# A change to a kernel

A Trainium2 kernel in raw Bass. Each change is traced through the code before it is run; then its result is given, and at the end why.

## The inputs

From the reference program:

~~~python
kernel_name = 'mk_adaln_attn_ffn_d2_seqx_r8_00ec2e'
~~~

The reference program's inputs, by name, type and shape:

~~~text
x: float32 [4, 256, 256]
fside_BxSxS_0: float32 [4, 256, 256]
cond_512: float32 [4, 64]
L0_cond_w: float32 [256]
L0_cond_u: float32 [256]
L0_attn_Wq: float32 [256, 256]
L0_attn_bq: float32 [256]
L0_attn_Wk: float32 [256, 256]
L0_attn_bk: float32 [256]
L0_attn_Wv: float32 [256, 256]
L0_attn_bv: float32 [256]
L0_attn_Wo: float32 [256, 256]
L0_attn_bo: float32 [256]
L0_cond2_w: float32 [256]
L0_cond2_u: float32 [256]
L0_ffn_W1: float32 [1024, 256]
L0_ffn_b1: float32 [1024]
L0_ffn_W2: float32 [256, 1024]
L0_ffn_b2: float32 [256]
L1_cond_w: float32 [256]
L1_cond_u: float32 [256]
L1_attn_Wq: float32 [256, 256]
L1_attn_Wk: float32 [256, 256]
L1_attn_Wv: float32 [256, 256]
L1_attn_Wb: float32 [256, 16]
L1_attn_bb: float32 [16]
L1_attn_Wo: float32 [256, 256]
L1_cond2_w: float32 [256]
L1_cond2_u: float32 [256]
L1_ffn_wg: float32 [256, 8]
L1_ffn_fc1_w: float32 [8, 256, 1024]
L1_ffn_fc1_b: float32 [8, 1024]
L1_ffn_fc2_w: float32 [8, 1024, 256]
L1_ffn_fc2_b: float32 [8, 256]
~~~

## The kernel

This version passes the check below. Parts that the changes do not touch are left out, as marked.

~~~python
from contextlib import ExitStack
import numpy as np
import concourse.bass as bass
from concourse import mybir
F32 = mybir.dt.float32
F32R = mybir.dt.float32r
BF16 = mybir.dt.bfloat16
I32 = mybir.dt.int32
ALU = mybir.AluOpType
ACT = mybir.ActivationFunctionType
AX = mybir.AxisListType
P = 128
B, T, D = 4, 256, 256
N = B * T
CT = D // P
H = 16
HD = D // H
HALF = HD // 2
QT = T // P
VW = HD + 1
NW = 2
NV = 3
GH = 4
NG = H // GH
NGS = (H // GH, 3 * H // GH)
HID = 1024
MT = HID // P
E = 8
CAP = 2 * N // E
TD = 64
NT = N // P
BLK = 32
NB = P // BLK
NS = T // BLK
HQ = 4
Q4 = H // HQ
QP = Q4 // 2
KG = 9
KP = 8
NK = 3
VB = Q4 * HD + Q4
RUNS_Q = ((0, 1), (0, 2), (1, 3), (0, 1))
RUNS_K = ((0, 2), (0, 2), (0, 1), (2, 3))
SROWS = sum(hi - lo for lo, hi in RUNS_Q) * HD
MROWS = SROWS + 2
MASKED = -1e30
NO_KEY = 1e20
TWO_BF16_ONES = float(np.array([0x3F803F80], np.uint32).view(np.float32)[0])
EXP30 = float(np.exp(np.float32(30.0)))
ROUND = 12582912.0
QMAX = 7.0
THRESHOLD = 0.05
SCORE_SCALE = 1.0 / HD ** 0.5
PRODUCTS = ((0, 0), (0, 1), (1, 0))
RINGS = {
    ("proj", 0): ("big", ("act", "dve")), ("proj", 1): ("mid", ("dve",)), ("vproj", None): ("mid", ("act", "dve")),
    ("scores", 0): ("big", ("dve",)), ("scores", 1): ("mid", ("dve",)),
    ("probs", 0): ("big", ("act",)), ("probs", 1): ("mid", ("act",)),
    ("kscores", None): ("mid", ("act",)), ("kdiag", None): ("mid", ("act",)), ("kprobs", None): ("mid", ("act",)),
    ("pv", 0): ("big", ("act",)), ("pv", 1): ("mid", ("act",)),
    ("otr", 0): ("big", ("dve",)), ("otr", 1): ("mid", ("dve",)),
    ("oT", 0): ("big", ("act",)), ("oT", 1): ("mid", ("act",)),
    ("wo", 0): ("big", ("dve",)), ("wo", 1): ("mid", ("dve",)),
    ("fc1", None): ("big", ("act",)), ("fc2", None): ("big", ("act",)),
    ("count", None): ("mid", ("act",)), ("ytok", None): ("mid", ("act",)), ("xtok", None): ("mid", ("act",)), ("dispT", None): ("small", ("dve",)),
    ("up", None): ("duo", ("dve",)), ("down", None): ("rest", ("dve",)),
    ("max", None): ("small", ("act",)), ("kmax", None): ("small", ("act",)),
    ("solve", None): ("small", ("dve",)),
    ("route", None): ("mid", ("dve",)), ("rank", None): ("small", ("dve",)),
    ("slots", None): ("small", ("dve",)), ("gates", None): ("small", ("dve",)),
}
BANKS = {"big": ((0, 1, 2), (3, 4, 5)), "mid": ((0,), (1,), (2,), (3,)), "small": ((6,), (7,)),
         "duo": ((0, 1), (3, 4)), "rest": ((2,), (5,))}
def ring_of(step):
    if (step[0], None) in RINGS:
        return RINGS[step[0], None]
    return RINGS.get((step[0], step[1] if len(step) > 1 else None))
def group_blocks(g):
    return (7,) if g < 2 else ((0, 6), (1, 5), (2, 4))[g // 2 - 1] if g < 8 else (3,)
def group_heads(g):
    return (0, Q4) if g == 8 else (g % 2 * QP, g % 2 * QP + QP)
def later_blocks(g):
    return ((0,), (1, 6), (2, 5), (3, 4))[g // 2]
def score_heads(j):
    t, r = divmod(j, 3)
    return (4 * t, 4 * t + 4) if r == 2 else (4 * t + 2 * r, 4 * t + 2 * r + 2)
def spread(chain, ahead):
    o = []
    for i, unit in enumerate(chain):
        o += [unit] + ahead[i * len(ahead) // len(chain):(i + 1) * len(ahead) // len(chain)]
    return o
def first_layer():
    units = [(0, 2), (1, 0), (0, 3), (1, 1), (2, 0), (2, 1), (1, 2), (3, 0), (2, 2), (1, 3), (3, 1), (2, 3), (3, 2), (3, 3)]
    stream = [("wkv", *units[0])]
    for i, unit in enumerate(units):
        stream += [("wkv", *units[i + 1])] if i + 1 < len(units) else []
        stream += [("back", *unit), ("weigh", *unit)]
    stream = iter(stream)
    order, vector = [], []
    def both(*steps):
        order.extend(steps)
        vector.extend(steps)
    def others(*steps):
        order.extend(steps)
    def vec(*steps):
        vector.extend(steps)
    def recur(n=1):
        for _ in range(n):
            step = next(stream)
            both(step)
            if step[0] == "wkv":
                both(("scale", *step[1:]))
    both(("keys", 0), ("values", 0), ("wkv", 0, 0), ("scale", 0, 0), ("keys", 1), ("back", 0, 0), ("weigh", 0, 0), ("gate", 0, 0))
    both(("values", 1), ("wkv", 0, 1), ("scale", 0, 1), ("back", 0, 1))
    others(("proj", 0, 0))
    vec(("proj", 0, 0))
    both(("largest", 0), ("split", 0, 0), ("weigh", 0, 1), ("gate", 0, 1), ("keys", 2), ("keys", 3), ("values", 2))
    recur(1)
    others(("proj", 0, 1))
    both(("values", 3), ("largest", 1))
    vec(("proj", 0, 1))
    both(("scores", 0, 0, 0), ("limit", 0), ("limit", 1))
    recur(1)
    both(("scores", 0, 0, 1), ("split", 0, 1), ("scores", 0, 0, 2))
    recur(1)
    both(("scores", 0, 0, 3), ("minus", 0, 0), ("max", 0, 0), ("ternary", 0))
    recur(1)
    for b in range(B):
        nxt, third, last = b + 1 < B, b + 2 < B, b - 1
        if third:
            both(("gate", 0, b + 2))
        both(("probs", 0, b, 0))
        if nxt:
            both(("scores", 0, b + 1, 0))
        if b:
            both(("oT", 0, last))
        recur()
        both(("probs", 0, b, 1))
        if nxt:
            both(("scores", 0, b + 1, 1))
        if third:
            others(("proj", 0, b + 2))
        if b:
            others(("wo", 0, last))
        recur()
        if third:
            vec(("proj", 0, b + 2))
        if b:
            vec(("wo", 0, last))
            both(("gate", 1, last))
        else:
            both(("ternary", 1))
        both(("probs", 0, b, 2))
        if nxt:
            both(("scores", 0, b + 1, 2))
        recur()
        both(("probs", 0, b, 3))
        if nxt:
            both(("scores", 0, b + 1, 3), ("minus", 0, b + 1))
        if b:
            others(("fc1", last, 0), ("fc1", last, 1))
        if nxt:
            others(("max", 0, b + 1))
        if third:
            both(("split", 0, b + 2))
        recur()
        recur()
        both(("pv", 0, b))
        if b == 0:
            both(("alpha", 0), ("alpha", 1))
        recur()
        if b:
            others(("fc2", last))
        others(("otr", 0, b))
        recur()
        if b:
            vec(("fc2", last))
        vec(("otr", 0, b))
        if b < B - 1:
            recur()
    last = B - 1
    both(("oT", 0, last))
    recur(2)
    both(("wo", 0, last), ("gate", 1, last))
    others(("fc1", last, 0), ("fc1", last, 1), ("fc2", last))
    for step in stream:
        both(step)
        if step[0] == "wkv":
            both(("scale", *step[1:]))
    vec(("fc2", last))
    both(("quant",))
    return order, vector
def make_order():
    def groups(kind, layer, b):
        n = {"kscores": KG, "kprobs": KP}.get(kind, NGS[layer])
        return [(kind, layer, b, j) for j in range(n)]
    o = first_layer()[0]
    def vproj(b):
        return [("vproj", b, 0), ("vproj", b, 1)]
    def pv(b):
        return [("pv", 1, b, 0), ("pv", 1, b, 1)]
    def otr(b):
        return [[("otr", 1, b, 0)], [("otr", 1, b, 1)]]
    def keys_then_queries(b):
        return [("proj", 1, b, 1), ("split", 1, b, 1), ("proj", 1, b, 0), ("split", 1, b, 0)]
    o += [("requant", 0), ("gate", 2, 0)] + keys_then_queries(0) + [("qload", 0)] + vproj(0) + [("requant", 1), ("gate", 2, 1)]
    o += keys_then_queries(1) + [("qload", 1)] + vproj(1) + [("requant", 2), ("requant", 3), ("gate", 2, 2)]
    o += groups("kscores", 1, 0) + [("kmax", 1, 0)] + groups("scores", 1, 0)[:6] + [("kdiag", 0, 0), ("kdiag", 0, 1), ("den", 0), ("blocks", 0)]
    o += groups("kprobs", 1, 0) + groups("scores", 1, 0)[6:] + [("minus", 1, 0), ("max", 1, 0)]
    o += groups("kscores", 1, 1) + [("kmax", 1, 1)] + keys_then_queries(2)
    o += [("kdiag", 1, 0), ("kdiag", 1, 1), ("den", 1), ("blocks", 1)] + groups("kprobs", 1, 1) + groups("probs", 1, 0) + [("qload", 2)] + vproj(2)
    def one_each(steps):
        return [[step] for step in steps]
    def queries(b):
        return one_each(groups("scores", 1, b)) + [[("minus", 1, b), ("max", 1, b)]]
    def out(b):
        return [[("oT", 1, b)], [("wo", 1, b), ("gate", 3, b)]]
    p1, p2, p3 = (one_each(groups("probs", 1, b)) for b in range(1, B))
    def inverted(b):
        return one_each(groups("kscores", 1, b)) + [[("kmax", 1, b)]], [[("kdiag", b, 0)], [("kdiag", b, 1), ("den", b), ("blocks", b)]]
    (k2, d2), (k3, d3) = inverted(2), inverted(3)
    ahead = [k2 + [[("gate", 2, 3)], [("proj", 1, 3, 1), ("split", 1, 3, 1)]] + d2 + [[("proj", 1, 3, 0), ("split", 1, 3, 0)]] + one_each(vproj(3))
             + queries(1),
             k3 + otr(0) + d3 + p1[:4] + [[("oT", 1, 0)]] + p1[4:8] + out(0)[1:] + p1[8:] + [[("qload", 3)]] + queries(2),
             otr(1) + p2[:4] + [[("oT", 1, 1)]] + p2[4:8] + out(1)[1:] + p2[8:]
             + queries(3),
             otr(2) + p3[:4] + [[("oT", 1, 2)]] + p3[4:8] + out(2)[1:] + p3[8:]]
    for b in range(B):
        solve = [[("inverse", b), ("solve", b, 0, 0), ("solve", b, 0, 1)]]
        for s in range(1, NS):
            solve += [[(kind, b, s - (kind == "update"), half) for half in range(2)] for kind in ("update", "solve")]
        o += sum(spread(solve, ahead[b]), [])
        if b + 2 < B:
            o += groups("kprobs", 1, b + 2)[:6]
        else:
            o += [("route", i) for i in range(B - 1) if b == B - 1] + [("count",)] * (b == B - 1)
        o += pv(b)
        if b + 2 < B:
            o += groups("kprobs", 1, b + 2)[6:]
    last = sum(out(B - 1), [])
    o += [("wfirst", 0, 0), ("otr", 1, B - 1, 0), ("otr", 1, B - 1, 1), ("wsplit", 0, 0), last[0], ("wfirst", 0, 1)] + last[1:]
    o += [("wfirst", 1, 0), ("wsplit", 0, 1), ("route", B - 1)] + [("ytok", i) for i in range(B)] + [("xtok", i) for i in range(B)]
    o += [("wfirst", 1, 1), ("choice", 0), ("choice", 1), ("rank", 0), ("rank", 1), ("onehot", 0), ("slots", 0), ("gather", 0)]
    o += [("wsplit", 1, 0), ("weights",), ("dispT", 0), ("gates", 0), ("up", 0, 0), ("onehot", 1), ("onehot", 2), ("slots", 1), ("gather", 1)]
    o += [("slots", 2), ("gather", 2), ("hsplit", 0, 0), ("up", 0, 1), ("wsplit", 1, 1), ("dispT", 1), ("onehot", 3), ("slots", 3)]
    for e in range(E - 2):
        o += [("hsplit", e, 1), ("wsplit", e + 2, 0), ("up", e + 1, 0), ("dispT", e + 2)]
        more = [("gather", e + 3)] if e + 3 < E else []
        o += more + [("hsplit", e + 1, 0), ("down", e, 0), ("down", e, 1)] + [("onehot", n) for n in range(e + 4, min(E, e + 5))]
        o += [("wsplit", e + 2, 1), ("up", e + 1, 1)] + [("slots", n) for n in range(e + 4, min(E, e + 5))]
    o += [("hsplit", E - 2, 1), ("up", E - 1, 0), ("hsplit", E - 1, 0), ("down", E - 2, 0), ("down", E - 2, 1), ("up", E - 1, 1),
          ("hsplit", E - 1, 1), ("down", E - 1, 0), ("down", E - 1, 1)]
    return o
ORDER = make_order()
def lag(order):
    o, held, solving = [], [], False
    for step in order:
        if step[0] == "den":
            o += held
            held = []
        chain = step[0] in ("inverse", "update", "solve", "den", "blocks")
        if step[0] == "inverse":
            solving = True
        if solving and not chain:
            if step[0:2] == ("gate", 2):
                o.append(step)
                continue
            if step[0] == "minus" or step[0] == "kscores" and step[3] == KG - 1:
                o += held + [step]
                held = []
                continue
# ... lines 272 to 279 left out
        if step[0] in ("update", "solve") and step[-1] == 1 or not solving:
# ... lines 281 to 283 left out
DVE_ORDER = lag(first_layer()[1] + ORDER[len(first_layer()[0]):])
assert all([s for s in DVE_ORDER if s[0] == k] == [s for s in ORDER if s[0] == k]
           for k in ("wkv", "weigh", "gate", "minus", "split"))
assert [s for s in DVE_ORDER if ring_of(s) and ring_of(s)[0] == "big" and "dve" in ring_of(s)[1]] == \
    [s for s in ORDER if ring_of(s) and ring_of(s)[0] == "big" and "dve" in ring_of(s)[1]]
def count_rings():
    seen = {r: 0 for r in BANKS}
    freed = {(r, s, e): 0 for r in BANKS for s in range(len(BANKS[r])) for e in ("act", "dve")}
    last = {}
    out = {}
    for step in ORDER:
# ... lines 295 to 298 left out
        n = seen[ring]
        slot = n % len(BANKS[ring])
        before = {}
        for bank in BANKS[ring][slot]:
            before.update(last.get(bank, {}))
        seen[ring] += 1
        after = {}
# ... lines 306 to 312 left out
USE = count_rings()
NUMBER = {}
for _step in ORDER:
    NUMBER[_step] = sum(1 for s in NUMBER if s[0] == _step[0])
CONSTS = {"ident": P, "tri": P, "ones": P, "cos": T, "sin": CT * T, "masks": 4 * P, "rev": E,
          "trash": 2 * NT}
CONST_W = sum(CONSTS.values())
CONST_AT = {}
# ... lines 321 to 324 left out
COLS = {"w": 4 * CT, "u": 4 * CT, "bq": CT, "bk": CT, "bo": CT, "b1": MT, "b2": CT, "fb1": E * MT}
COL_W = sum(COLS.values())
COL_AT = {}
# ... lines 328 to 331 left out
PARTS_W = 2 * 2 * (CT * HID + MT * D + MT * CAP + CT * CAP)
def program(nc, d):
    with ExitStack() as ctx:
        def sem(name):
            return ctx.enter_context(nc.semaphore(name))
        words = (nc.sbuf_usable_end - nc.sbuf_base) // 4 - 16
        with nc.sbuf_tensor("arena", [P, words], F32) as arena:
            pass
        ctx.enter_context(nc.sbuf_tensor("below_parts", [P, words - PARTS_W], F32))
        psum = ctx.enter_context(nc.psum_tensor("psum", [P, 8, 512], F32))
        top = [0]
        def take(n, at=None):
            if at is None:
                at, top[0] = top[0], top[0] + n
                assert top[0] <= words, (top[0], words)
            return arena[:, at:at + n]
        def v3(ap, a):
            return ap.rearrange("p (a b) -> p a b", a=a)
# ... lines 350 to 356 left out
        QK, KQ, QK_STRICT, KQ_STRICT = range(4)
# ... lines 358 to 365 left out
        G = [v3(take(CT * N), CT) for _ in range(2)]
# ... lines 367 to 387 left out
        otok = v3(take(QT * D), QT)
        oT = v3(take(CT * T), CT)
        mnegs = {k: take(QT * H) for k in ("max", "kmax")}
        mparts = {k: take(QT * H).bitcast(BF16) for k in ("max", "kmax")}
        mT = [take(P // 2).bitcast(BF16) for _ in range(2)]
        rec = take(QT * H)
# ... lines 394 to 419 left out
        def oraw(layer, b):
            return v3(oraw0 if layer == 0 else invT[b % 2], 4)
# ... lines 422 to 436 left out
        def parts_of(name, rows, n):
            return [[ctx.enter_context(nc.sbuf_tensor(f"{name}_{which}_parts{i}", [P, rows, n], F32R))
                     for which in ("first", "second")] for i in range(2)]
# ... lines 440 to 442 left out
        w_parts = [fc1_parts, parts_of("fc2", MT, D)]
        rows_order = [s for s in ORDER if s[0] in ("max", "kmax")]
        tern_flat = take(CT * HID, at=r1 + 4 * (H * T // 2))
        oraw0 = take(QT * H * 32, at=r1 + 5 * (H * T // 2))
# ... lines 447 to 449 left out
        def tern_tmp(i):
            return v3(tern_flat, (CT, MT)[i])
        def tern_junk(i):
            return v3(prob_flat[:, i * CT * HID:(i + 1) * CT * HID], (CT, MT)[i])
        def tern_part(i, k):
            return small[:, 8 + 3 * i + k:9 + 3 * i + k]
        def limit(i, k):
            return small[:, 24 + 2 * i + k:25 + 2 * i + k]
        def x_count(g, b):
            return (g - 1) * B + b + 1
        def stack_of(name, layer, b):
            return b % (NK if layer and name == "k" else 2)
        def stack_count(name, layer, b):
            loads = [(l, i) for l in range(layer + 1) for i in range(B) if (l, i) <= (layer, b) and (l or name != "kq")
                     and stack_of(name, l, i) == stack_of(name, layer, b)]
            return 16 * len(RUNS_Q) * len(loads)
        def row_count(name, layer, b):
            n = b // 2 + 1
            if layer and name == "q":
                n += B // 2
            return 16 * n * (1 if name == "q" else HQ)
        R = {}
        rt_at = [0]
        def ra(n):
            rt_at[0] += n
            return rt[:, rt_at[0] - n:rt_at[0]]
# ... lines 476 to 489 left out
        def big(slot, bank):
            return psum[:, 3 * slot + bank, :]
        def wide(slot):
            return psum[:, 3 * slot:3 * slot + 2, :]
        def bank_of(slot):
            return psum[:, slot, :]
        def one(layer, slot):
            return bank_of(slot) if layer else wide(slot)[:, 0, :]
        def heads_of(layer, slot, j):
            if layer:
                first, last = score_heads(j)
                n = last - first
                return [(n == QP, first, last, bank_of(slot).rearrange("p (h t) -> p h t", h=n))]
            return [(True, j * GH, (j + 1) * GH, wide(slot).rearrange("p a (h t) -> p (a h) t", h=2)),
                    (False, j * GH, (j + 1) * GH, big(slot, 2).rearrange("p (h t) -> p h t", h=GH))]
        def block_cols(slot, heads, most, n):
            at = 0 if n == most else heads * most
            return bank_of(slot)[:, at:at + heads * n].rearrange("p (q n) -> p q n", q=heads)
        def score_cols(slot, g, s):
            first, last = group_heads(g)
            return block_cols(slot, last - first, (group_blocks(g)[-1] + 1) * BLK, (s + 1) * BLK)
        def later_cols(slot, g, s):
            return block_cols(slot, QP, T - (later_blocks(g)[0] + 1) * BLK, T - (s + 1) * BLK)
        def acc(half):
            return psum[:, 4 + half, :].rearrange("p (q i) -> p q i", q=QP)
        def single(slot):
            return psum[:, 6 + slot, :]
# ... lines 517 to 522 left out
        ones_ready = sem("ones_rows_ready")
# ... lines 524 to 536 left out
        parts_ready = [sem(f"{n}_parts_ready") for n in ("q", "k")]
# ... lines 538 to 574 left out
        HALVES = [slice(i * H // 2, (i + 1) * H // 2) for i in range(2)]
        def bt(b):
            return slice(b * T, (b + 1) * T)
        def wait_done(eng, step, by):
            ring, slot, n, before, after = USE[step]
            eng.wait_ge(freed[ring, slot, by], after[by])
        def wait_pe(eng, step):
            eng.wait_ge(written[USE[step][0]], USE[step][2] + 1)
        Z_PER_B = 2 * (NS - 1)
        def z_count(b, s, half):
            return Z_PER_B * b + 2 * (s - 1) + half + 1
        def upd_count(b, s, half):
            return Z_PER_B * b + 2 * s + half + 1
        @block.sync
        def _(sp):
# ... lines 590 to 603 left out
            def load_half(e, i):
                if e >= NW:
                    sp.wait_ge(w_second[i], e - NW + 1)
                sp.dma_start(fcw[e % NW][i], d[("fc1", "fc2")[i]][e]).then_inc(w_loaded[e % NW], 16)
            def load_expert(e):
                for i in range(2):
                    load_half(e, i)
            def load_stack(name, layer, b, i, runs):
                at = stack_of(name, layer, b)
                rows = d["parts"][layer * B + b, i].rearrange("a c (e h) t -> (a c e) h t", h=H)
                r = 0
                for lo, hi in runs:
                    sp.dma_start(stack[name, at][r:r + (hi - lo) * HD, :, :], rows[lo * HD:hi * HD, :, :]
                                 ).then_inc(stacked[name, at], 16)
                    r += (hi - lo) * HD
            for step in ORDER:
                kind = step[0]
                if kind == "split":
                    layer, b = step[1:3]
                    n = layer * B + b
                    of = step[3:] or (1, 0)
                    for o in of:
                        sp.wait_ge(parts_ready[o], n + 1)
                        sp.dma_start(d["parts"][n, 1 - o].rearrange("a c p t -> p a c t"),
                                     part[:, o].rearrange("p a (c t) -> p a c t", c=CT)).then_inc(parts_stored[o], 16)
                    if 1 in of:
                        sp.wait_ge(parts_stored[1], 16 * (n + 1))
                        if layer == 0 and b >= 2:
                            wait_pe(sp, ("probs", 0, b - 2, NGS[0] - 1))
                        elif layer == 1:
                            wait_pe(sp, ("probs", 0, b + 2, NGS[0] - 1) if b < 2 else ("probs", 1, max(0, b - NK), NGS[1] - 1)
                                    if b >= NK else ("fc2", B - 1))
                        load_stack("k", layer, b, 0, RUNS_K)
                        if layer:
# ... lines 638 to 641 left out
                            elif b >= 2:
                                wait_pe(sp, ("kprobs", 1, b - 2, KP - 1))
                            load_stack("kq", layer, b, 0, RUNS_Q)
                    if layer == 0:
                        sp.wait_ge(parts_stored[0], 16 * (n + 1))
                        load_stack("q", layer, b, 1, RUNS_Q)
                elif kind == "qload":
                    b = step[1]
                    sp.wait_ge(parts_stored[0], 16 * (B + b + 1))
                    wait_pe(sp, ("probs", 0, b + 2, NGS[0] - 1) if b < 2 else ("probs", 1, b - 2, NGS[1] - 1))
                    load_stack("q", 1, b, 1, RUNS_Q)
                elif kind in ("max", "kmax"):
                    _, layer, b = step
                    name = "q" if kind == "max" else "kq"
# ... lines 656 to 678 left out
                elif kind == "pv" and step[1] == 1 and step[2] and step[3] == 0:
                    b = step[2]
                    wait_pe(sp, ("probs", 1, b, NGS[1] - 1))
                    if b == B - 1:
                        sp.wait_ge(w_loaded[0], 16)
                    for e, i in (((1, 1),), ((0, 0),), ((0, 1), (1, 0)))[b - 1]:
                        load_half(e, i)
                    if b == B - 1:
                        wait_pe(sp, ("vproj", B - 1, 1))
                        sp.dma_start(b2b, d["fb2"].rearrange("(o e) c -> o e c", o=1).to_broadcast([P, E, D])).then_inc(b2_loaded, 16)
                elif kind in ("ytok", "xtok"):
# ... lines 690 to 701 left out
        def _(pe):
            def acquire(step):
                ring, slot, n, before, after = USE[step]
                for key in before:
                    pe.wait_ge(freed[key], before[key])
                return slot
            def mm(out, lhsT, rhs, start=True, stop=True):
                return nc.tensor.matmul(out, lhsT, rhs, start=start, stop=stop)
            def wrote(step, ins):
                ins.then_inc(written[USE[step][0]], 1)
            count = {}
            for step in ORDER:
                kind = step[0]
                i = count.get(kind, 0)
                count[kind] = i + 1
                if kind == "proj":
                    layer, b = step[1:3]
                    g = 0 if layer == 0 else 2
                    pe.wait_ge(gated, NUMBER["gate", g, b] + 1)
                    if b == 0:
                        pe.wait_ge(loaded[f"att{layer}"], 16 * (5 if layer == 0 else 3))
# ... lines 723 to 731 left out
                        for t in range(QT):
                            for ci in range(CT):
                                tok = b * T + t * P
                                last = mm(big(slot, 2)[:, t * D:(t + 1) * D], y[:, ci, tok:tok + P], wv[:, ci, :],
                                          ci == 0, ci == CT - 1)
                    wrote(step, last)
                elif kind == "vproj":
                    _, b, a = step
                    if b == 0:
                        pe.wait_ge(loaded["wv1"], 32)
                    slot = acquire(step)
                    for s in range(a * NB, (a + 1) * NB):
                        for ci in range(CT):
                            tok = b * T + s * BLK
                            for hh in range(HQ):
                                out = bank_of(slot)[hh * BLK:(hh + 1) * BLK, (s % NB) * VB:(s % NB + 1) * VB]
                                last = mm(out, G[0][:, ci, tok:tok + BLK], wvb[:, ci, hh, :], ci == 0, ci == CT - 1)
                    wrote(step, last)
                elif kind == "kscores":
                    _, layer, b, g = step
                    if g == 0:
                        pe.wait_ge(stacked["kq", b % 2], stack_count("kq", layer, b))
                        pe.wait_ge(stacked["k", stack_of("k", layer, b)], stack_count("k", layer, b))
                    slot = acquire(step)
                    q_, k_ = stack["kq", b % 2], stack["k", stack_of("k", layer, b)]
                    mask = maskb[:, QK_STRICT, :]
                    blocks = group_blocks(g)
                    first, end = group_heads(g)
                    for s in blocks:
                        n = (s + 1) * BLK
                        for q in range(first, end):
                            for hh in range(HQ):
                                h = hh * Q4 + q
                                mm(score_cols(slot, g, s)[hh * BLK:(hh + 1) * BLK, q - first, :], q_[0:SROWS, h, s * BLK:(s + 1) * BLK],
                                   k_[0:SROWS, h, 0:n], s == blocks[0] and q == first, False)
                    for s in blocks:
                        n = (s + 1) * BLK
                        for hh in range(HQ):
                            rows = slice(hh * BLK, (hh + 1) * BLK)
                            last = mm(score_cols(slot, g, s)[rows, :, n - BLK:n], identb[:, rows],
                                      mask[:, rows].unsqueeze(1).to_broadcast([P, end - first, BLK]), False, s == blocks[-1])
                    wrote(step, last)
                elif kind == "kdiag":
                    _, b, a = step
                    pe.wait_ge(mrows["kq", b % 2], row_count("kq", 1, b))
                    if b == 0:
                        pe.wait_ge(ones_ready, NK)
                    slot = acquire(step)
                    q_, k_ = stack["kq", b % 2], stack["k", stack_of("k", 1, b)]
                    mask = maskb[:, KQ_STRICT, :]
                    for m in range(BLK // 2):
                        s, q = divmod(a * BLK // 2 + m, Q4)
                        for hh in range(HQ):
                            h = hh * Q4 + q
                            cols_ = slice(s * BLK, (s + 1) * BLK)
                            mm(bank_of(slot)[hh * BLK:(hh + 1) * BLK, m * BLK:(m + 1) * BLK], k_[0:MROWS, h, cols_],
                               q_[0:MROWS, h, cols_], m == 0, False)
                    for hh in range(HQ):
                        rows = slice(hh * BLK, (hh + 1) * BLK)
                        last = mm(bank_of(slot)[rows, :].rearrange("p (m i) -> p m i", i=BLK), identb[:, rows],
                                  mask[:, rows].unsqueeze(1).to_broadcast([P, BLK // 2, BLK]), False, True)
                    wrote(step, last)
                elif kind == "kprobs":
                    _, layer, b, g = step
                    slot = acquire(step)
                    q_, k_ = stack["kq", b % 2], stack["k", stack_of("k", layer, b)]
                    for s in later_blocks(g):
                        cols_ = later_cols(slot, g, s)
                        for q in range(g % 2 * QP, g % 2 * QP + QP):
                            for hh in range(HQ):
                                h = hh * Q4 + q
                                last = mm(cols_[hh * BLK:(hh + 1) * BLK, q % QP, :],
                                          k_[0:MROWS, h, s * BLK:(s + 1) * BLK], q_[0:MROWS, h, (s + 1) * BLK:T])
                    wrote(step, last)
                elif kind == "scores":
                    _, layer, b, j = step
                    par = b % 2
                    if j == 0:
                        pe.wait_ge(stacked["q", par], stack_count("q", layer, b))
                        pe.wait_ge(stacked["k", stack_of("k", layer, b)], stack_count("k", layer, b))
                        if i == 0:
                            pe.wait_ge(casts_ready, 4)
                    slot = acquire(step)
                    q_, k_ = stack["q", par], stack["k", stack_of("k", layer, b)]
                    mask = maskb[:, QK, :]
                    for late, first, end, out in heads_of(layer, slot, j):
                        rows, n = (slice(P, T), T) if late else (slice(0, P), P)
                        for h in range(first, end):
                            mm(out[:, h - first, :], q_[0:SROWS, h, rows], k_[0:SROWS, h, 0:n], layer == 0 or h == first, False)
                            if layer == 0:
                                last = mm(out[:, h - first, n - P:n], identb, mask, False, True)
                        if layer:
                            last = mm(out[:, :, n - P:n], identb, mask.unsqueeze(1).to_broadcast([P, end - first, P]), False, True)
                    wrote(step, last)
                elif kind in ("max", "kmax"):
                    n = rows_order.index(step)
                    pe.wait_ge(mparts_ready[kind], NUMBER[step] + 1)
                    slot = acquire(step)
                    out = single(slot)[:, 0:P // 2].bitcast(BF16)
                    wrote(step, nc.tensor.transpose(out[0:2 * QT * H, :], mparts[kind], identb))
                elif kind == "probs":
                    _, layer, b, j = step
                    par = b % 2
                    if j == 0:
                        pe.wait_ge(mrows["q", par], row_count("q", layer, b))
                        if b == 0:
                            pe.wait_ge(ones_ready, NK if layer else 2)
                    slot = acquire(step)
                    q_, k_ = stack["q", par], stack["k", stack_of("k", layer, b)]
# ... lines 841 to 850 left out
                elif kind == "pv":
                    layer, b = step[1:3]
                    wait_done(pe, ("probs", layer, b, NGS[layer] - 1), "act")
                    if layer == 0:
                        wait_done(pe, ("proj", 0, b), "dve")
                        val = vflat[b % NV]
                    else:
# ... lines 858 to 866 left out
                    wrote(step, last)
                elif kind == "otr":
                    layer, b = step[1:3]
                    wait_done(pe, ("pv", layer, b, 1) if layer else ("pv", 0, b), "act")
# ... lines 871 to 877 left out
                    wrote(step, last)
                elif kind == "oT":
                    _, layer, b = step
                    wait_done(pe, ("otr", 1, b, 1) if layer else ("otr", 0, b), "dve")
                    slot = acquire(step)
                    out = v3(one(layer, slot), CT)
# ... lines 884 to 888 left out
                elif kind == "wo":
                    _, layer, b = step
                    wait_done(pe, ("oT", layer, b), "act")
                    slot = acquire(step)
                    out = v3(one(layer, slot), CT)
                    for co in range(CT):
                        for ci in range(CT):
                            last = mm(out[:, co, :], wo[:, ci, co * P:(co + 1) * P], oT[:, ci, :],
                                      ci == 0, ci == CT - 1)
                    wrote(step, last)
                elif kind == "fc1":
                    _, b, half = step
                    if i == 0:
                        pe.wait_ge(tern_ready, 2)
                    pe.wait_ge(gated, NUMBER["gate", 1, b] + 1)
                    slot = acquire(step)
                    out = wide(slot).rearrange("p a (m t) -> p (a m) t", m=2)
# ... lines 906 to 920 left out
                elif kind == "update":
                    _, b, s, half = step
                    wait_done(pe, ("solve", b, s, half), "dve")
                    if s == 0:
                        wait_done(pe, ("kprobs", 1, b, KP - 1), "act")
                        if b == 0:
                            pe.wait_ge(pad_ready, 1)
# ... lines 928 to 935 left out
                elif kind == "solve":
                    _, b, s, half = step
                    if s == 0:
                        pe.wait_ge(invT_ready, b + 1)
                        wait_done(pe, ("vproj", b, 1), "act")
                    else:
                        pe.wait_ge(z_ready, z_count(b, s, half))
# ... lines 943 to 951 left out
                elif kind == "route":
                    b = step[1]
                    pe.wait_ge(gated, NUMBER["gate", 3, b] + 1)
                    pe.wait_ge(loaded["att1"], 16 * 4)
                    slot = acquire(step)
# ... lines 957 to 979 left out
                    def earlier(out, rows):
                        mm(out, trib, rows, True, False)
                        for t in range(NT - 1):
                            last = mm(out[:, t + 1:], onesb, rows[:, t:t + 1].to_broadcast([P, NT - 1 - t, E]), False, t == NT - 2)
                        return last
# ... lines 985 to 1049 left out
        def _(act):
            own = [0]
            def step_(ins):
                own[0] += 1
                ins.then_inc(act_own, 1)
            def settle():
                act.wait_ge(act_own, own[0])
            def filled(step):
                wait_pe(act, step)
                return USE[step][1]
            def give_back(step, ins):
                ins.then_inc(freed[USE[step][0], USE[step][1], "act"], 1)
            A = nc.scalar.activation
# ... lines 1063 to 1066 left out
            for step in ORDER:
# ... lines 1068 to 1109 left out
                elif kind == "proj" and step[1] == 0:
# ... lines 1111 to 1113 left out
                    if n:
                        for o in range(2):
                            act.wait_ge(parts_ready[o], n)
                            act.wait_ge(parts_stored[o], 16 * n)
                    for o, bias in ((0, col["bq"]), (1, col["bk"])):
# ... lines 1119 to 1187 left out
                elif kind == "pv":
                    layer, b = step[1:3]
                    slot = filled(step)
                    if layer == 0:
                        if b:
                            wait_pe(act, ("otr", 0, b - 1))
                    else:
                        wait_pe(act, ("solve", b, NS - 1, 1))
# ... lines 1196 to 1236 left out
                elif kind == "fc2":
                    b = step[1]
                    slot = filled(step)
                    if b:
                        wait_pe(act, ("pv", 0, b) if b < B - 1 else ("oT", 0, b))
                    for c in range(CT):
                        ins = A(ffn[b][:, c, :], big(slot, 0)[:, c * T:(c + 1) * T], ACT.Identity,
# ... lines 1244 to 1292 left out
        def _(dve):
            V = nc.vector
            own = [0]
            def st(ins):
                own[0] += 1
                ins.then_inc(dve_own, 1)
            def settle():
                dve.wait_ge(dve_own, own[0])
            def link(ins):
                st(ins)
                settle()
            def filled(step):
                wait_pe(dve, step)
                return USE[step][1]
            def give_back(step, ins):
                ins.then_inc(freed[USE[step][0], USE[step][1], "dve"], 1)
            def after_give_back(step):
                wait_done(dve, step, "dve")
            def r3(name, s=None):
                return v3(R[name] if s is None else R[name][s], NT)
            def e8(ap):
                return ap.unsqueeze(2).to_broadcast([P, NT, E])
# ... lines 1315 to 1330 left out
            for step in DVE_ORDER:
# ... lines 1332 to 1363 left out
                elif kind == "weigh":
# ... lines 1365 to 1377 left out
                    if c == 2:
                        wait_pe(dve, ("proj", 0, b))
                    elif c == 3:
                        wait_pe(dve, ("fc1", b, 1))
# ... lines 1382 to 1411 left out
                elif kind == "split":
# ... lines 1413 to 1419 left out
                    else:
                        of, o = (1, 0), slice(0, 2)
                        wait_done(dve, ("proj", layer, b), "act")
                    link(V.tensor_tensor(qf[:, o], qf[:, o], part[:, o, 0], ALU.subtract))
                    link(V.tensor_copy(part[:, o, 1], qf[:, o]))
                    for i in of:
                        V.tensor_tensor(part[:, i, 2], qf[:, i], part[:, i, 1], ALU.subtract).then_inc(parts_ready[i], 1)
                    for i in of:
                        dve.wait_ge(parts_ready[i], n + 1)
                elif kind == "kscores":
                    _, layer, b, g = step
# ... lines 1431 to 1440 left out
                    if g == 0 and b:
                        wait_pe(dve, ("kmax", 1, b - 1))
                        wait_done(dve, ("kscores", layer, b - 1, KG - 1), "act")
                    link(V.tensor_scalar_min(hi, mneg[:, ss, qs], NO_KEY))
                    link(V.scalar_tensor_tensor(out=lo, in0=mneg[:, ss, qs], scalar=NO_KEY, in1=hi, op0=ALU.min,
                                                op1=ALU.subtract))
                    V.tensor_tensor(nbias.rearrange("p (s q) -> p s q", q=Q4)[:, ss, qs], hi, lo, ALU.add).then_inc(nbias_ready, 1)
                    if g == KG - 1:
                        dve.wait_ge(nbias_ready, NUMBER[step] + 1)
                        V.nop().then_inc(mparts_ready["kmax"], 1)
                elif kind == "scores":
                    _, layer, b, j = step
# ... lines 1453 to 1569 left out
                elif kind == "den":
                    b = step[1]
                    wait_done(dve, ("kscores", 1, b, KG - 1), "act")
                    link(V.tensor_scalar_max(ncc[b], ncc[b], 1e-20))
                    link(V.reciprocal(ncc[b], ncc[b]))
                    link(V.scalar_tensor_tensor(out=ncc[b], in0=ncc[b], scalar=-1.0, in1=beta[b % 2], op0=ALU.mult,
                                                op1=ALU.mult))
                elif kind == "blocks":
                    b = step[1]
                    if b >= 2:
                        dve.wait_ge(inv_ready, b - 1)
                    wait_done(dve, ("kdiag", b, 1), "act")
                    st(V.transpose(cTs[b % 2], ncc[b]))
                    st(V.transpose(blkAs[b % 2].rearrange("p (i j) -> p i j", i=BLK), diag.rearrange("p (n i) -> p i n", i=BLK)))
                    settle()
                    V.nop().then_inc(blocks_ready, 1)
                elif kind == "inverse":
                    b = step[1]
                    dve.wait_ge(inv_ready, b + 1)
                    if b >= 2:
                        wait_pe(dve, ("otr", 1, b - 2, 1))
                    V.transpose(invT[b % 2].rearrange("p (n i) -> p i n", i=BLK),
                                blkX.rearrange("p (i j) -> p i j", i=BLK)).then_inc(invT_ready, 1)
# ... lines 1593 to 1687 left out
                elif kind == "weights":
# ... lines 1689 to 1691 left out
                    for i in range(2):
                        st(V.tensor_tensor(R["gate"][i], R["m"][i], R["rec"], ALU.mult))
                    settle()
                    st(V.tensor_tensor(r3("t1"), r3("oh", 0), e8(R["gate"][0]), ALU.mult))
                    link(V.tensor_tensor(r3("free"), r3("oh", 1), e8(R["gate"][1]), ALU.mult))
                    link(V.tensor_tensor(R["t1"], R["t1"], R["free"], ALU.add))
                    share, half = (R[k].rearrange("p (n s) -> p n s", s=2) for k in ("share", "half"))
# ... lines 1699 to 1743 left out
                elif kind == "down":
                    _, e, s = step
                    slot = filled(step)
                    dve.wait_ge(bias_ready, 2 * e + s + 1)
                    row = eo[e % 2][:, s, :]
                    settle()
                    ins = V.scalar_tensor_tensor(out=row, in0=big(slot, 2)[:, 0:D], scalar=slot_gate[:, 2 * e + s:2 * e + s + 1],
                                                 in1=row, op0=ALU.mult, op1=ALU.add)
                    give_back(step, ins)
        @block.gpsimd
        def _(pool):
            own = [0]
            def link(ins):
                own[0] += 1
                ins.then_inc(pool_own, 1)
                pool.wait_ge(pool_own, own[0])
            RED = bass.bass_isa.ReduceOp
            G_ = nc.gpsimd
            def ones_rows(par):
                two = stack["k", par][SROWS:MROWS, :, :].rearrange("p h t -> p (h t)").bitcast(F32)
                G_.memset(two, TWO_BF16_ONES).then_inc(ones_ready, 1)
                pool.wait_ge(ones_ready, par + 1)
            ones_rows(0)
            ones_rows(1)
            for flat in vflat + [uflat]:
                G_.memset(flat, 1.0).then_inc(aug_ready, 1)
            for step in ORDER:
                kind = step[0]
                if kind == "largest":
                    i = step[1]
                    pool.wait_ge(tern_in, i + 1)
                    G_.partition_all_reduce(small[:, 34 + i:35 + i], small[:, 32 + i:33 + i], P, RED.max
                                            ).then_inc(tern_max, 1)
                    pool.wait_ge(tern_max, i + 1)
                elif kind == "ternary":
                    i = step[1]
                    pool.wait_ge(tern_above, 2 * (i + 1))
                    pool.wait_ge(tern_abs, i + 1)
                    G_.partition_all_reduce(small[:, 16 + 3 * i:19 + 3 * i], small[:, 8 + 3 * i:11 + 3 * i], P, RED.add
                                            ).then_inc(tern_sum, 1)
                    pool.wait_ge(tern_sum, i + 1)
                elif kind == "quant":
                    pool.wait_ge(amax_in, 1)
                    G_.partition_all_reduce(small[:, 65:66], small[:, 64:65], P, RED.max).then_inc(amax_out, 1)
                    pool.wait_ge(amax_out, 1)
                elif kind == "qload" and step[1] == 0:
                    pool.wait_ge(parts_ready[0], B + 1)
                    wait_done(pool, ("fc2", B - 1), "act")
                    pool.wait_ge(gate_ready, NUMBER["weigh", 3, B - 1] + 1)
                    ones_rows(2)
                    G_.memset(ublk, 0.0).then_inc(pad_ready, 1)
                elif kind == "wo" and step[1] == 0 and step[2] == B - 1:
                    wait_pe(pool, step)
                    for w_, n_ in ((wq, "wq1"), (wk, "wk1"), (wo, "wo1")):
                        G_.dma_start(w_, d[n_]).then_inc(loaded["att1"], 16)
                elif kind == "blocks":
                    b = step[1]
                    if b == B - 1:
                        wait_pe(pool, ("vproj", B - 1, 1))
                        G_.dma_start(wgate, d["wg"]).then_inc(loaded["att1"], 16)
                    pool.wait_ge(blocks_ready, b + 1)
                    if b:
                        pool.wait_ge(invT_ready, b)
                    A3 = blkAs[b % 2].rearrange("p (i j) -> p i j", i=BLK)
                    X3 = blkX.rearrange("p (i j) -> p i j", i=BLK)
                    link(G_.tensor_tensor(A3, A3, cTs[b % 2].unsqueeze(2).to_broadcast([P, BLK, BLK]), ALU.mult))
                    link(G_.memset(blkX, 0.0))
                    link(G_.affine_select(out=X3, in_=X3, compare_op=ALU.not_equal, fill=1.0, base=0,
                                          pattern=[[1, BLK], [-1, BLK]], channel_multiplier=0))
                    for k in range(BLK - 1):
                        rows, w = BLK - 1 - k, k + 1
                        tmp = blkT[:, 0:rows * w].rearrange("p (i j) -> p i j", i=rows)
                        link(G_.tensor_tensor(tmp, A3[:, k + 1:BLK, k:k + 1].to_broadcast([P, rows, w]),
                                              X3[:, k:k + 1, 0:w].to_broadcast([P, rows, w]), ALU.mult))
                        ins = G_.tensor_tensor(X3[:, k + 1:BLK, 0:w], X3[:, k + 1:BLK, 0:w], tmp, ALU.add)
                        if k < BLK - 2:
                            link(ins)
                        else:
                            ins.then_inc(inv_ready, 1)
                            pool.wait_ge(inv_ready, b + 1)
                elif kind == "gather":
                    e = step[1]
                    if e == 0:
                        pool.wait_ge(ytok_stored, 16 * B)
                    if e >= 2:
                        wait_pe(pool, ("dispT", e - 2))
                    pool.wait_ge(ids_ready, e + 1)
                    for s in range(2):
                        G_.indirect_dma_start(out=dtok[e % 2][:, s, :], out_offset=None, in_=d["disp"][0:N, :],
                                              in_offset=bass.IndirectOffsetOnAxis(ap=ids[:, 2 * e + s:2 * e + s + 1], axis=0)
                                              ).then_inc(dtok_loaded[e % 2], 16)
                elif kind == "down":
                    _, e, s = step
                    if e == 0 and s == 0:
                        pool.wait_ge(xtok_stored, 16 * B)
                    if e and s == 0:
                        pool.wait_ge(scattered, 16 * 2 * e)
                    wait_done(pool, step, "dve")
                    G_.indirect_dma_start(out=d["out"], out_offset=bass.IndirectOffsetOnAxis(
                        ap=ids[:, 2 * e + s:2 * e + s + 1], axis=0), in_=eo[e % 2][:, s, :], in_offset=None, compute_op=ALU.add
                    ).then_inc(scattered, 16)
def _tables():
# ... lines 1846 to 1857 left out
    out["rev"] = np.tile(E - np.arange(E), (P, 1))
    out["trash"] = E * CAP + np.arange(2 * NT)[None, :] * P + p[:, None]
    return np.concatenate([np.asarray(out[k], np.float32) for k in CONSTS], axis=1)
def _rows(a):
    return np.ascontiguousarray(a.reshape(-1, P, a.shape[-1]).transpose(1, 0, 2))
def _col(a):
    return a.reshape(-1, P).T
def kernel(**inputs):
# ... lines 1866 to 1886 left out
    for name, arr in arrays.items():
        arrays[name] = np.ascontiguousarray(arr)
        d[name] = nc.dram_tensor(name, arr.shape, mybir.dt.from_np(arr.dtype), kind="ExternalInput").ap()
    d["parts"] = nc.dram_tensor("parts", (2 * B, 2, 3, CT, P, T), BF16, kind="Internal").ap()
    d["disp"] = nc.dram_tensor("dispatched", (E * CAP + 2 * N, D), F32, kind="Internal").ap()
    d["eo"] = nc.dram_tensor("expert_rows", (E * CAP, D), F32, kind="Internal").ap()
    d["out"] = nc.dram_tensor("out", (N, D), F32, kind="ExternalOutput").ap()
# ... lines 1894 to 1897 left out
~~~

## The check

Each version is built for the chip and then run in the instruction-level simulator with its race detector on. The run must end, and the outputs must be finite and agree with the reference within bounds. A version can fail by a data race, a semaphore race, a deadlock, NaN or inf, wrong values, a read of memory that it has not written, or a refusal by the build. The simulator fills memory that was never written with NaN and refuses most reads of bytes that still belong to an earlier tile.

## Change 1, to the kernel above

~~~diff
--- before.py
+++ after.py
@@ -201,14 +201,16 @@
         return [("pv", 1, b, 0), ("pv", 1, b, 1)]
     def otr(b):
         return [[("otr", 1, b, 0)], [("otr", 1, b, 1)]]
-    def keys_then_queries(b):
-        return [("proj", 1, b, 1), ("split", 1, b, 1), ("proj", 1, b, 0), ("split", 1, b, 0)]
-    o += [("requant", 0), ("gate", 2, 0)] + keys_then_queries(0) + [("qload", 0)] + vproj(0) + [("requant", 1), ("gate", 2, 1)]
-    o += keys_then_queries(1) + [("qload", 1)] + vproj(1) + [("requant", 2), ("requant", 3), ("gate", 2, 2)]
-    o += groups("kscores", 1, 0) + [("kmax", 1, 0)] + groups("scores", 1, 0)[:6] + [("kdiag", 0, 0), ("kdiag", 0, 1), ("den", 0), ("blocks", 0)]
-    o += groups("kprobs", 1, 0) + groups("scores", 1, 0)[6:] + [("minus", 1, 0), ("max", 1, 0)]
-    o += groups("kscores", 1, 1) + [("kmax", 1, 1)] + keys_then_queries(2)
-    o += [("kdiag", 1, 0), ("kdiag", 1, 1), ("den", 1), ("blocks", 1)] + groups("kprobs", 1, 1) + groups("probs", 1, 0) + [("qload", 2)] + vproj(2)
+    def keys(b):
+        return [("proj", 1, b, 1), ("split", 1, b, 1)]
+    def queries_of(b):
+        return [("proj", 1, b, 0), ("split", 1, b, 0)]
+    o += [("requant", 0), ("gate", 2, 0)] + keys(0) + vproj(0) + [("requant", 1), ("requant", 2), ("requant", 3), ("gate", 2, 1)]
+    o += groups("kscores", 1, 0) + [("kmax", 1, 0)] + keys(1) + [("kdiag", 0, 0), ("kdiag", 0, 1), ("den", 0), ("blocks", 0)]
+    o += queries_of(0) + [("qload", 0)] + groups("kprobs", 1, 0) + queries_of(1) + [("qload", 1)] + vproj(1)
+    o += groups("kscores", 1, 1) + [("kmax", 1, 1), ("gate", 2, 2)] + groups("scores", 1, 0)[:6]
+    o += [("kdiag", 1, 0), ("kdiag", 1, 1), ("den", 1), ("blocks", 1)] + groups("scores", 1, 0)[6:] + [("minus", 1, 0), ("max", 1, 0)]
+    o += keys(2) + groups("kprobs", 1, 1)
     def one_each(steps):
         return [[step] for step in steps]
     def queries(b):
@@ -219,11 +221,12 @@
     def inverted(b):
         return one_each(groups("kscores", 1, b)) + [[("kmax", 1, b)]], [[("kdiag", b, 0)], [("kdiag", b, 1), ("den", b), ("blocks", b)]]
     (k2, d2), (k3, d3) = inverted(2), inverted(3)
-    ahead = [k2 + [[("gate", 2, 3)], [("proj", 1, 3, 1), ("split", 1, 3, 1)]] + d2 + [[("proj", 1, 3, 0), ("split", 1, 3, 0)]] + one_each(vproj(3))
-             + queries(1),
-             k3 + otr(0) + d3 + p1[:4] + [[("oT", 1, 0)]] + p1[4:8] + out(0)[1:] + p1[8:] + [[("qload", 3)]] + queries(2),
-             otr(1) + p2[:4] + [[("oT", 1, 1)]] + p2[4:8] + out(1)[1:] + p2[8:]
-             + queries(3),
+    p0 = one_each(groups("probs", 1, 0))
+    mixed = [unit for pair in zip(k2, p0) for unit in pair] + p0[len(k2):]
+    ahead = [mixed + one_each(vproj(2)) + [[("gate", 2, 3)], keys(3)] + d2 + [queries_of(2), [("qload", 2)], queries_of(3)]
+             + one_each(vproj(3)),
+             queries(1)[:6] + k3 + otr(0) + d3 + queries(1)[6:] + p1[:4] + [[("oT", 1, 0)]] + p1[4:8] + out(0)[1:] + p1[8:] + [[("qload", 3)]],
+             otr(1) + queries(2) + p2[:4] + [[("oT", 1, 1)]] + p2[4:8] + out(1)[1:] + p2[8:] + queries(3),
              otr(2) + p3[:4] + [[("oT", 1, 2)]] + p3[4:8] + out(2)[1:] + p3[8:]]
     for b in range(B):
         solve = [[("inverse", b), ("solve", b, 0, 0), ("solve", b, 0, 1)]]
@@ -774,8 +777,8 @@
                 elif kind == "kdiag":
                     _, b, a = step
                     pe.wait_ge(mrows["kq", b % 2], row_count("kq", 1, b))
-                    if b == 0:
-                        pe.wait_ge(ones_ready, NK)
+                    if b in (0, NK - 1):
+                        pe.wait_ge(ones_ready, b + 1)
                     slot = acquire(step)
                     q_, k_ = stack["kq", b % 2], stack["k", stack_of("k", 1, b)]
                     mask = maskb[:, KQ_STRICT, :]
@@ -1786,8 +1789,8 @@
                     pool.wait_ge(amax_in, 1)
                     G_.partition_all_reduce(small[:, 65:66], small[:, 64:65], P, RED.max).then_inc(amax_out, 1)
                     pool.wait_ge(amax_out, 1)
-                elif kind == "qload" and step[1] == 0:
-                    pool.wait_ge(parts_ready[0], B + 1)
+                elif step == ("split", 1, 0, 1):
+                    pool.wait_ge(parts_ready[1], B + 1)
                     wait_done(pool, ("fc2", B - 1), "act")
                     pool.wait_ge(gate_ready, NUMBER["weigh", 3, B - 1] + 1)
                     ones_rows(2)
~~~

### Trace

1. Hunks in order.
 - Pre-solve ORDER: `keys_then_queries` becomes `keys` and `queries_of`. `kscores 1,0` moves before the query projection of batch 0, `requant 1..3` come earlier, and `probs 1,0`, `vproj(2)` and `qload 2` leave this part. Touches the mid ring, stacks k/kq/q and `parts`.
 - `ahead`: ahead[0] mixes `kscores 1,2` with `probs 1,0`, then vproj(2), gate 2,3, keys(3), d2, both remaining query projections, qload 2 and vproj(3). `queries(1)` goes to ahead[1], `queries(2)` to ahead[2].
 - `kdiag`: `ones_ready` is waited to b+1 for b = 0 and 2.
 - gpsimd: `ones_rows(2)` and the `ublk` memset run at `("split", 1, 0, 1)`, behind `parts_ready[1]`.

2. Is a step lost or doubled? Layer 1 has keys 0, 1, 2 before the solve and 3 in ahead[0]; queries_of 0, 1 before and 2, 3 in ahead[0]; vproj 0, 1 before and 2, 3 in ahead[0]. qloads are 0, 1, then 2, then 3 at the end of ahead[1]. `probs 1,0` is p0: k2 has 10 units, p0 has 12, so `zip` takes 10 pairs and `p0[len(k2):]` the last 2. `queries(1)` has 13 units, split 6 and 7. Each appears once.

3. Ones rows. `kdiag 0` reads k stack 0 through MROWS; ones_ready >= 1 is `ones_rows(0)`. `kdiag 1` has no wait and reads stack 1. Does anything cover count 2? `probs 0,0` on the same PE stream ran `pe.wait_ge(ones_ready, NK if layer else 2)`. For b = 2, stack 2 needs 3: `probs 1,0` already waited NK, and kdiag waits 3 itself. `kscores 1,2` reads only `0:SROWS`. Later key loads write SROWS rows and leave the ones alone. Covered.

4. Moved Pool block. Its wait of B+1 = 5 on parts_ready[1] is met by DVE in split(1,0,1), which needs PE proj(1,0,1). The waits on `("fc2", B - 1)` act and `gate_ready` stay. The allocation of stack k2 and `ublk` is left out, so an overlap with query scratch cannot be checked. Update s = 0 still waits `pad_ready`.

5. Stack k. keys(3) loads stack 3%3 = 0 and SP waits `("probs", 1, max(0, b - NK), NGS[1] - 1)` = probs 1,0,11. Could that come later in ORDER and hang? `mixed` contains all 12 before keys(3). PE issues probs 1,0 after scores, kdiag and kprobs of batch 0, so all readers of stack 0 precede the wait. keys(2) uses fresh stack 2 behind fc2.

6. Stack kq. keys(2) waits kprobs(1,0,7), which stands earlier. keys(3) waits kprobs(1,1,7), last of the pre-solve part. For b < 2 the lines are left out. kmax(1,2) rows are sent by SP after that load. Count `row_count("kq",1,2)` is 16·2·4 = 128; batch 0's wait for 64 cannot be met by kmax 2, since SP sends it only after kprobs(1,0).

7. Stack q. qload 2 waits probs(1,0,11), earlier in ahead[0]. qload 3 waits probs(1,1,11), and p1[8:] stands just before it. scores 1,2 sit in ahead[2] after qload 2; scores 1,3 after qload 3. Row counts: probs 1,0 waits 16·3 = 48 and probs 1,2 waits 64, with max(1,2) after qload 2 on SP. SP waits `parts_stored[0]` at 16·(4+b+1) for each qload, and every matching store is issued at an earlier split step.

8. G[0] reads. `vproj` waits no `gated`; it relies on proj(1,b,·). keys(0), (1), (2), (3) each precede their vproj on PE, and each `proj` runs `pe.wait_ge(gated, ...)`. Gate 2,b precedes each, and requants precede gates. proj(1,0,0) waits att1 at 48; the fourth att1 load is at blocks(3), after vproj(3,1). No foreign increment reaches it.

9. Does the DVE lag deadlock the mid ring of 4? The chain has 1 + 2·7 = 15 units. ahead[0] has 22+2+1+1+2+3+2 = 33 units, at most 3 between chain units. ahead[1] has 13+10+2+2+12+1+2 = 42, also at most 3. Each unit takes at most one mid slot. DVE's printed condition acts after a half-1 step, its body being left out; if held steps go out there, PE never needs a slot from its own segment. kmax needs the last kscores and max needs minus; both are emitted at once with the held steps. In ahead[2] `otr(1)` is followed by 13 query units before oT, so `wait_done otr` is reachable.

10. Build asserts. Gates stay in order: gate 2,2 is before the solve and gate 2,3 before any gate 3. Splits are held first-in first-out. Minus keeps order. No layer-1 step before the experts uses the big ring.

11. `den` reads `beta[b % 2]` after waiting only for kscores(1,b,8) on ACT. Who writes beta? `VB = Q4 * HD + Q4` suggests vproj. For b = 0, 1, 3 vproj precedes kscores on ACT. For b = 2 it now follows kscores 8, so that wait alone would no longer cover an ACT write. The vproj ring is freed by ("act", "dve"), so DVE also works on each vproj, and den comes after it on DVE. Whether that DVE work waits for ACT's part is left out. This stays open.

12. beta[0] reuse: vproj(2) comes after den(0) in ORDER, and vproj(3) after den(1), as a two-slot buffer needs. The write is in left-out lines.

13. inverse/blocks. DVE blocks(3) waits inv_ready >= 2, given by Pool's blocks(1). Pool's blocks(2) waits invT_ready >= 2, given by inverse(1) at the head of the next chain; DVE inverse(1) needs only inv_ready 2. inverse(2) waits otr(1,0,1), in ahead[1]. No cycle.

14. Expert loads. The half loaded at pv(1,1) waits probs(1,1,11). scores(1,2) now come later than that; they read q0 and k2, while batch 1's own stacks are q1 and k1. k1 has no later reader. The pv(1,2) load waits probs(1,2,11), the last reader of q0 and k2. The exact placement is left out, but nothing printed contradicts it.

15. Weighing: every printed wait names a step earlier in ORDER, and every stack reuse is covered. The riskiest new access for which a line is printed is the keys(3) load over stack k0, closed by the probs 1,0,11 wait. The remaining doubt is beta for batch 2, a possible data race resting on unseen lines. The forecast is a pass, with a data race as the alternative.

Verdict before the run: it passes the check (chance of passing: 70 in 100).

### Result

The version passed the check.

## Why change 1 passed

A near version deadlocked:

~~~text
DeadlockException: Deadlock detected!
simulate(): machine quiescent with 9 timeline(s) still parked — deadlock:
  Core 0: PL waits for DVE, DVE waits for ACT, ACT waits for PE, PE waits for PL.
  Core 0: PL is stuck at I-10280 (TensorTensor, kernel.py:1812): blocks_ready (Sem188) is 0 and must be >= 1. DVE I-8805 (EventSemaphore, just before kernel.py:1410) would add 1, but comes 2 instructions after I-8802, where DVE is stuck; 3 more instructions would add to it.
[cut]
~~~

From that version to this one:

~~~diff
--- before.py
+++ after.py
@@ -224,5 +224,5 @@
     p0 = one_each(groups("probs", 1, 0))
     mixed = [unit for pair in zip(k2, p0) for unit in pair] + p0[len(k2):]
-    ahead = [mixed + [[("gate", 2, 3)], keys(3)] + d2 + [queries_of(2), [("qload", 2)]] + one_each(vproj(2)) + [queries_of(3)]
+    ahead = [mixed + one_each(vproj(2)) + [[("gate", 2, 3)], keys(3)] + d2 + [queries_of(2), [("qload", 2)], queries_of(3)]
              + one_each(vproj(3)),
              queries(1)[:6] + k3 + otr(0) + d3 + queries(1)[6:] + p1[:4] + [[("oT", 1, 0)]] + p1[4:8] + out(0)[1:] + p1[8:] + [[("qload", 3)]],
@@ -778,6 +778,6 @@
                     _, b, a = step
                     pe.wait_ge(mrows["kq", b % 2], row_count("kq", 1, b))
-                    if b == 0:
-                        pe.wait_ge(ones_ready, NK)
+                    if b in (0, NK - 1):
+                        pe.wait_ge(ones_ready, b + 1)
                     slot = acquire(step)
                     q_, k_ = stack["kq", b % 2], stack["k", stack_of("k", 1, b)]
@@ -1790,6 +1790,6 @@
                     G_.partition_all_reduce(small[:, 65:66], small[:, 64:65], P, RED.max).then_inc(amax_out, 1)
                     pool.wait_ge(amax_out, 1)
-                elif kind == "qload" and step[1] == 0:
-                    pool.wait_ge(parts_ready[0], B + 1)
+                elif step == ("split", 1, 0, 1):
+                    pool.wait_ge(parts_ready[1], B + 1)
                     wait_done(pool, ("fc2", B - 1), "act")
                     pool.wait_ge(gate_ready, NUMBER["weigh", 3, B - 1] + 1)
~~~

The easiest place to break was the ring between Pool and PE around batch 0. ORDER now puts `("kdiag", 0, 0)` to `("blocks", 0)` before `("qload", 0)`. In the code SP, PE, ACT and Pool take their steps in ORDER, and DVE takes its own in `DVE_ORDER`. Pool's `blocks` step runs `pool.wait_ge(blocks_ready, b + 1)`. DVE adds that only after `wait_done(dve, ("kdiag", b, 1), "act")`, and ACT needs PE's kdiag.

In the near version that kdiag first ran `pe.wait_ge(ones_ready, NK)`, so 3. The third count comes from `ones_rows(2)`, which sat under `("qload", 0)`, behind Pool's own `blocks` step. Only 2 counts existed. The message shows this ring: Pool waits for DVE, DVE for ACT, ACT for PE, PE for Pool, with `blocks_ready` at 0. The part shown does not name `ones_ready`; that link comes from the code.

Here `elif step == ("split", 1, 0, 1):` puts `ones_rows(2)` ahead of `blocks`. Its `parts_ready[1]` wait of `B + 1`, 5, is met by the key split. Also `pe.wait_ge(ones_ready, b + 1)` asks batch 0 for 1, the count for k stack 0, and batch 2 for 3, the count for stack 2. By the printed waits either edit alone breaks this ring (not run). The third difference, the place of `vproj(2)`, lies in `ahead[0]`, after `("blocks", 0)`, and is no part of it.

On a chip. No chip run of this version is shown, and a pass in the simulator leaves that open.

The trace in hindsight. The forecast was right. Step 15's "every printed wait names a step earlier in ORDER" holds only for waits that name a step: Pool's `blocks(2)` waits for an `invT_ready` count that `inverse(1)`, later in ORDER, posts, as step 13 found. Steps 3 and 4 came nearest: they recounted the ones rows (1, 2 and 3 for stacks 0, 1 and 2) and found the Pool wait of 5 met by the key split. Neither asked whether Pool reaches `ones_rows(2)` before its `blocks_ready` wait, and step 13 followed the inverse ring without `ones_ready`. Step 15 then named the k stack 0 load as the riskiest access, so the real risk was closed only in part.

The counts 10, 12, 13, 15, 33, 42, 128, 48 and 64 recount correctly. Steps 4, 6, 9, 11, 12 and 14 leaned on left-out lines. The pass settles, for the checker, step 11's doubt over `beta` for batch 2, step 4's overlap, and the held DVE steps of step 9.

To carry over. When a reorder of an in-order step list moves a consumer ahead of the step where another engine posts its semaphore, check that the posting engine reaches that increment before any of its own waits that depend on the consumer. Also check, where a wait asks for more counts than its own buffer needs, that the extra ones do not depend on the waiting step.
